# A change to a kernel

A Trainium2 kernel in raw Bass. Each change is traced through the code before it is run; then its result is given, and at the end why.

## The inputs

From the reference program:

~~~python
kernel_name = 'mk_seq_preln_d2_jaxref_r8_2521b6'
~~~

The reference program's inputs, by name, type and shape:

~~~text
L0_attn_x: float32 [2, 1024, 128]
L0_attn_w_qkv: float32 [384, 128]
L0_attn_w_proj: float32 [128, 128]
L0_attn_b_proj: float32 [128]
L0_attn_w_dwc: float32 [128, 3]
L0_attn_b_dwc: float32 [128]
L0_ffn_router_w: float32 [8, 128]
L0_ffn_w1: float32 [8, 128, 512]
L0_ffn_w2: float32 [8, 512, 128]
L1_attn_Wa: float32 [128, 128]
L1_attn_Wx: float32 [128, 128]
L1_attn_ba: float32 [128]
L1_attn_bx: float32 [128]
L1_attn_Lam: float32 [128]
L1_ffn_router_scale: float32 [128]
L1_ffn_router_w: float32 [128, 8]
L1_ffn_gating_w: float32 [8, 2, 256, 128]
L1_ffn_linear_w: float32 [8, 256, 128]
L1_ffn_per_expert_scale: float32 [8]
~~~

## The kernel

This version passes the check below. Parts that the changes do not touch are left out, as marked.

~~~python
import concourse.bass as bass
from concourse import mybir
from contextlib import ExitStack
BATCH, SEQ, CH = 2, 1024, 128
TOKENS = BATCH * SEQ
P = 128
TILES = TOKENS // P
# ... lines 8 to 13 stand in the diff
LN_EPS = 1e-5
RMS_EPS = 1e-6
EXPERTS, TOP = 8, 2
HID0, HID1 = 512, 256
SLOT_TILES = TOKENS * TOP // P + EXPERTS - 1
# ... lines 19 to 24 left out
CHUNK = 1024
WCOLS = EXPERTS * (HID0 + HID0 + 2 * HID1 + HID1)
CHUNKS = WCOLS // CHUNK
CHUNKS0 = EXPERTS * 2 * HID0 // CHUNK
# ... lines 29 to 31 left out
def two_layers(nc, x, wqkv, wproj, cols, rows, wpack, wa, wx, out, upto=99):
    f32, f32r, i32, u32 = mybir.dt.float32, mybir.dt.float32r, mybir.dt.int32, mybir.dt.uint32
    ALU, ACT, AX = mybir.AluOpType, mybir.ActivationFunctionType, mybir.AxisListType
# ... lines 35 to 40 left out
    with ctx:
        def sb(name, shape, dt=f32):
            return ctx.enter_context(nc.sbuf_tensor(name, shape, dt))
        def sem(name):
            return ctx.enter_context(nc.semaphore(name))
        X = sb("X", [P, TILES, CH])
        XN = sb("XN", [P, TILES, CH])
        XNT = sb("XNT", [P, GROUPS, GT])
        BQ = sb("BQ", [P, 2, GROUPS, GT])
        O = sb("O", [P, BATCH, SEQ + 2])
        PBF = sb("PBF", [P, TOP * TILES * XW])
        PB = PBF[:, :].rearrange("p (k t c) -> p k t c", k=TOP, t=TILES)
# ... lines 53 to 61 left out
        COLS = sb("COLS", [P, C_END])
        ROWS = sb("ROWS", [1, CH + EXPERTS])
# ... lines 64 to 70 stand in the diff
        PAD = sb("PAD", [P, XW])
        IOTA8 = sb("IOTA8", [P, EXPERTS])
        EBASE = sb("EBASE", [P, EXPERTS])
# ... lines 74 to 81 left out
        MV = sb("MV", [P, 4, TILES, 2])
        VE = sb("VE", [P, 5, TILES])
# ... lines 84 to 102 stand in the diff
        TE = sb("TE", [P, 2, SLOT_TILES * EXPERTS])
        TR = sb("TR", [P, 3, SLOT_TILES])
# ... lines 105 to 117 left out
        bank = [ctx.enter_context(nc.psum_tensor(f"bank{i}", [P, 512], f32)) for i in range(8)]
        Q, K = BQ[:, 0], BQ[:, 1]
# ... lines 120 to 125 stand in the diff
                at += low * UP_COLS
                return W[:, at:at + CHUNK]
            pairs = W[:, 2 * at:2 * (at + CHUNK)].rearrange("p (n two c) -> p n two c", two=2, c=CH)
            return pairs[:, :, low, :]
        def chunk(c):
            at = (c if c < CHUNKS0 else c - CHUNKS0) * CHUNK
            raw = RAW[:, c % 2, :]
            return raw if at < UP_COLS else raw.rearrange("p (n c) -> p n c", c=CH)
        s = {}
# ... lines 135 to 149 stand in the diff
        NCONST = 0
# ... lines 151 to 179 left out
        def _(sp):
# ... lines 181 to 207 left out
            done = {1: "x1a", 2: "x1a", 3: "res_0", 4: "xc"}.get(upto, "res_1")
            for g in range(GROUPS):
                sp.wait_ge(s[done], g + 1)
# ... lines 211 to 213 left out
        def pool_rstd(pool, l, g):
            sl = slice(g * TG, (g + 1) * TG)
# ... lines 216 to 231 stand in the diff
                        PB[:, k, t, :], None, bounds_check=XROWS - 1, oob_is_err=False
                    ).then_inc(s[f"scat_{l}"], 16)
        def pool_ffn(pool, l):
# ... lines 235 to 248 left out
            for u in range(3):
                send(slice(u, u + 1), u, u + 1, None)
# ... lines 251 to 260 stand in the diff
            c = [0]
            def const(ins, wait=True):
                c[0] += 1
                ins.then_inc(s["const"], 1)
                if wait:
                    pool.wait_ge(s["const"], c[0])
# ... lines 267 to 287 stand in the diff
            const(g_.memset(EPSC[:, :], FOCUS_EPS), False)
            const(g_.iota(IOTA8[:, :], pattern=[[1, EXPERTS]], base=0, channel_multiplier=0,
# ... lines 290 to 298 left out
            def low(n, end=CHUNKS0):
                for _ in range(n):
                    k = wl[0]
                    if k >= end:
                        return
                    wl[0] += 1
                    pool.wait_ge(s["whi"], k + 1)
                    g_.tensor_tensor(part(k, 1), chunk(k), part(k, 0).bitcast(f32), ALU.subtract
                                     ).then_inc(s["wlo"], 1)
            pool.wait_ge(s["bias"], 1)
            for g in range(GROUPS):
                pool.wait_ge(s["norm"], TG * (g + 1))
# ... lines 311 to 363 stand in the diff
            F = HID0 if l == 0 else HID1
            def first(u, n):
# ... lines 366 to 376 left out
            def high(u, n, old):
                act.wait_ge(s["ht"], B + n)
                if old is not None:
                    act.wait_ge(s["y"], B + old)
                act_copy(act, HH[u][:, 0:F], bank[4 + u][:, 0:F], "hh")
# ... lines 382 to 413 left out
        def _(act):
            a_ = nc.scalar
# ... lines 416 to 421 left out
            def high(n, end=CHUNKS0):
                for _ in range(n):
                    k = wh[0]
                    if k >= end:
                        return
                    wh[0] += 1
                    act.wait_ge(s[f"wraw{k % 2}"], 16 * (k // 2 + 1))
                    act_copy(act, part(k, 0), chunk(k), "whi")
# ... lines 430 to 447 left out
            def attention_out(g):
                act.wait_ge(s["oT_ps"], g + 1)
                act_copy(act, O[:, g // 2, 1 + (g % 2) * GT:1 + (g % 2 + 1) * GT], v_bank[g][:, :],
                         "o")
            turned(0)
            for g in range(GROUPS):
# ... lines 454 to 507 stand in the diff
                if ln is not None:
# ... lines 509 to 541 stand in the diff
            up_h, up_l = (W[:, i * UP_COLS:(i + 1) * UP_COLS].rearrange("p (e n) -> p e n", e=EXPERTS)
# ... lines 543 to 573 left out
            def down(u, n, old):
# ... lines 575 to 580 left out
                for k in range(nk):
                    ks = slice(k * P, (k + 1) * P)
# ... lines 583 to 620 left out
        def _(pe):
# ... lines 622 to 682 left out
            def output(g):
                pe.wait_ge(s["o"], 2 * (g // 2) + 2)
                pe.wait_ge(s["wk"], 3)
# ... lines 686 to 691 stand in the diff
                        at = first + t * P + k
                        last = mm(bank[g % 2][:, t * P:(t + 1) * P], O[:, b, at:at + P], WK[:, k, :],
                                  start=(k == 0), stop=(k == 2))
                last.then_inc(s["proj"], 1)
# ... lines 696 to 713 left out
            attend(2)
# ... lines 715 to 733 stand in the diff
                pe.wait_ge(s["wawx"], 32)
                for g in range(GROUPS):
                    if g >= 2:
                        pe.wait_ge(s["t3"], g - 1)
                    transposes(pe, bank[g % 2], lambda t: XN[:, g * TG + t, :], g, 2, "t3_ps")
                    pe.wait_ge(s["t3"], g + 1)
                    if g >= 2:
                        pe.wait_ge(s["i"], g - 1)
# ... lines 742 to 756 stand in the diff
                nc.vector.bn_stats(ST[:, l, t], src(t)).then_inc(s["stats"], 1)
            for t in range(g * TG, (g + 1) * TG):
                v.wait_ge(s["stats"], l * TILES + t + 1)
                nc.vector.bn_aggr(MV[:, l, t], ST[:, l, t]).then_inc(s["aggr"], 1)
            v.wait_ge(s["aggr"], l * TILES + TG * (g + 1))
            sl = slice(g * TG, (g + 1) * TG)
            nc.vector.tensor_scalar_add(VE[:, l, sl], MV[:, l, sl, 1], LN_EPS).then_inc(s["ve"], 1)
        def ln_norm(v, l, g, src, dst):
            v.wait_ge(s["rstd"], l * GROUPS + g + 1)
# ... lines 766 to 774 stand in the diff
                v.wait_ge(s[f"chain_{l}"], chain[0])
# ... lines 776 to 842 stand in the diff
                link(V.tensor_tensor(pr[:, :, 4:5], pr[:, :, 4:5], pr[:, :, 6:7], ALU.mult))
                link(V.tensor_scalar(pr[:, :, 6:7], pr[:, :, 6:7], -1.0, 1.0, ALU.mult, ALU.add))
                link(V.tensor_tensor(pr[:, :, 4:5], pr[:, :, 4:5], pr[:, :, 6:7], ALU.add))
# ... lines 846 to 870 stand in the diff
            link(V.tensor_copy(CNT[:, l, 0], CNTI[:, l, 2]))
            link(V.tensor_tensor_scan(CNT[:, l, 1], ONES[:, 0:EXPERTS], CNT[:, l, 0], 0.0, ALU.mult, ALU.add))
            full = [P, SLOT_TILES, EXPERTS]
# ... lines 874 to 884 left out
        def dve_ffn(v, l):
# ... lines 886 to 933 left out
                weigh((u + 1) % 3, tile(last + u - 2), last + u - 1)
# ... lines 935 to 946 stand in the diff
            xrow = lambda t: X[:, t, :]
            v.wait_ge(s["small"], 32)
            v.wait_ge(s["const"], NC_TOTAL)
            V.tensor_scalar_mul(BD[:, :], ONES[:, :], COLS[:, C_BDWC:C_BDWC + 1]).then_inc(s["bd"], 1)
# ... lines 951 to 956 left out
            def features(g):
# ... lines 958 to 968 left out
                full = [P, TG, HEADS, HD]
# ... lines 970 to 977 left out
            def attended(g):
# ... lines 979 to 988 left out
            def projected(g):
                v.wait_ge(s["proj"], g + 1)
                v.wait_ge(s["xb"], g + 1)
                V.tensor_tensor(X[:, g * TG:(g + 1) * TG, :],
                                bank[g % 2][:, :].rearrange("p (t c) -> p t c", t=TG),
                                X[:, g * TG:(g + 1) * TG, :], ALU.add).then_inc(s["x1a"], 1)
# ... lines 995 to 997 left out
            def norm(g):
# ... lines 999 to 1018 left out
            features(3)
# ... lines 1020 to 1068 stand in the diff
                    V.tensor_tensor(K[:, g], K[:, g], XN[:, g * TG:(g + 1) * TG].rearrange("p t c -> p (t c)"),
                                    ALU.mult).then_inc(s["bt"], 1)
                    v.wait_ge(s["bt"], g + 1)
                    v.wait_ge(s["at"], g + 1)
                    if g:
                        v.wait_ge(s["yscan"], g)
                    b, first = g // 2, 1 + (g % 2) * GT
                    V.tensor_tensor_scan(O[:, b, first:first + GT], Q[:, g], K[:, g],
                                         0.0 if g % 2 == 0 else O[:, b, first - 1:first],
                                         ALU.mult, ALU.add).then_inc(s["yscan"], 1)
                def added(g):
                    v.wait_ge(s["yT"], g + 1)
# ... lines 1081 to 1098 stand in the diff
    import numpy as np
# ... lines 1100 to 1112 left out
def kernel(**inputs):
# ... lines 1114 to 1121 left out
    out = nc.dram_tensor("out_0", (BATCH, SEQ, CH), _mybir.dt.float32, kind="ExternalOutput").ap()
    two_layers(nc, *args, out, upto=UPTO)
    r = _run(nc, [{f"in_{n}": laid[n] for n in _INS}], core_ids=[0])
    return r.results[0]["out_0"]
UPTO = 5
~~~

## The check

Each version is built for the chip and then run in the instruction-level simulator with its race detector on. The run must end, and the outputs must be finite and agree with the reference within bounds. A version can fail by a data race, a semaphore race, a deadlock, NaN or inf, wrong values, a read of memory that it has not written, or a refusal by the build. The simulator fills memory that was never written with NaN and refuses most reads of bytes that still belong to an earlier tile. The race detector takes semaphore waits and drains, with what follows from them, as order. Queue order serves between TensorE's matmuls and transposes, except in the row-tile case below; on another engine it does not order a compute instruction's write after an earlier compute instruction's read, whatever the distance. It also counts as data races, when nothing orders them, two engines on one PSUM bank and 32-partition quadrant, reads included; two matmuls from different row tiles of one tiling mode into one bank and quadrant; and two Pool instructions in which different Q7 cores both read or both write the same 16 partitions, the cores being counted from each operand's start partition. A wait on an engine's compute instruction covers its earlier compute instructions. Most reads of SBUF or PSUM bytes last written under another tensor's name are refused, padding included.

## Change 1, to the kernel above

~~~diff
--- before.py
+++ after.py
@@ -8,6 +8,8 @@
 TG = 4
 GROUPS = TILES // TG
 GT = TG * P
+BT = TILES // BATCH
+BG = GROUPS // BATCH
 HEADS = 16
 HD = CH // HEADS
 FOCUS_EPS = 1e-6
@@ -64,7 +66,8 @@
         BIAS = sb("BIAS", [P, CH + EXPERTS])
         BD = sb("BD", [P, P])
         IDENT = sb("IDENT", [P, P])
-        UPPER = sb("UPPER", [P, P])
+        NLOWER = sb("NLOWER", [P, P])
+        RESET = sb("RESET", [P, EXPERTS, BT])
         ONES = sb("ONES", [P, P])
         HEADM = sb("HEADM", [P, P])
         NEGHALF = sb("NEGHALF", [P, TG])
@@ -84,19 +87,18 @@
         RSTD = sb("RSTD", [P, 5, TILES])
         ALAM = sb("ALAM", [P, 1])
         RSC = sb("RSC", [P, EXPERTS])
-        SSQ = sb("SSQ", [P, TILES])
-        SQJ = sb("SQJ", [P, 2, CH])
+        RMS = sb("RMS", [P, TILES])
         LG = sb("LG", [P, 2, TILES, EXPERTS])
         V8 = sb("V8", [P, 2, TILES, 8])
         I8 = sb("I8", [P, 2, TILES, 8], u32)
         IF = sb("IF", [P, 2, TILES, TOP])
-        OH = sb("OH", [P, 2, TILES, TOP * EXPERTS])
-        M = sb("M", [P, 2, TILES, EXPERTS])
-        MC = sb("MC", [P, 2, TILES + 1, EXPERTS])
+        OH = sb("OH", [P, 2, TILES, TOP, EXPERTS])
+        M = sb("M", [P, 2, BATCH, EXPERTS, BT])
+        MC = sb("MC", [P, 2, BATCH, EXPERTS, BT])
         EX = sb("EX", [P, 2, TILES, 8])
         PR = sb("PR", [P, 2, TILES, 8])
-        SP8 = sb("SP8", [P, 2, TG, EXPERTS])
-        SPP = sb("SPP", [P, 2, TG, TOP * EXPERTS])
+        SP8 = sb("SP8", [P, 2, BT, EXPERTS])
+        SPP = sb("SPP", [P, 2, BT, TOP, EXPERTS])
         SL = sb("SL", [P, 2, TILES, TOP], i32)
         CNT = sb("CNT", [P, 2, 4, EXPERTS])
         CNTI = sb("CNTI", [P, 2, 3, EXPERTS], i32)
@@ -120,6 +122,9 @@
         v_bank = [bank[3], bank[7]] * 2
         num_bank = [bank[6], bank[4]] * 2
         den_bank = [bank[2], bank[1], bank[2], bank[5]]
+        turn_bank = [[bank[0], bank[1], bank[3], bank[7]], [bank[0], bank[1]] * 2]
+        logit_bank = [[bank[6], bank[2]], [bank[2], bank[3]]]
+        rank_bank = [[bank[4], bank[5]], [bank[4], bank[5]]]
         def part(c, low):
             at = (c if c < CHUNKS0 else c - CHUNKS0) * CHUNK
             if at < UP_COLS:
@@ -135,15 +140,15 @@
         names = """x0 x1 x2 x3 wqkv wproj small wawx const dest wraw0 wraw1 whi wlo dumped out
           xnT_ps xnT q k v rq rk q2 k2 q3 k3 s3 r3 vr kv kvb
           num rden ot oT_ps o proj xb x1a bias_ps bias wk bd rsc alam
-          t3_ps t3 r_ps i_ps r i e t2 om sq at ix bt yscan yT xc""".split()
+          t3_ps t3 r_ps i_ps r i e t2 sq at msq ix bt yscan yT xc""".split()
         for n in names:
             s[n] = sem("s_" + n)
         for n in """stats aggr ve rstd norm xs0 xs1 xs2 xt xh xl h1 gel h ht hh hl y ys yo0 yo1 yo2
               meta sent yrow ylo ysfree""".split():
             s[n] = sem("s_" + n)
         for l in range(2):
-            for n in """nT_ps nT logit_ps lg exps ex sel rank_ps slot row scat count_ps padrow pads table
-              ssq mse rms sum
+            for n in """nT_ps nT logit_ps lg exps ex sel rank_ps slot row copy scat padrow pads table
+              mse rms sum
               yl0 yl1 yl2 yl3 res chain""".split():
                 s[f"{n}_{l}"] = sem(f"s_{n}_{l}")
         block = ctx.enter_context(nc.Block())
@@ -216,16 +221,16 @@
             pool.wait_ge(s["ve"], l * GROUPS + g + 1)
             nc.gpsimd.tensor_tensor(RSTD[:, l, sl], VE[:, l, sl], NEGHALF[:, :], ALU.pow
                                     ).then_inc(s["rstd"], 1)
-        def pool_route(pool, l, g):
-            if l == 1:
-                pool.wait_ge(s["mse_1"], g + 1)
-                sl = slice(g * TG, (g + 1) * TG)
-                nc.gpsimd.tensor_tensor(RSTD[:, 4, sl], VE[:, 4, sl], NEGHALF[:, :], ALU.pow
-                                        ).then_inc(s["rms_1"], 1)
-        def pool_scatter(pool, l, g):
-            pool.wait_ge(s[f"slot_{l}"], g + 1)
-            pool.wait_ge(s[f"row_{l}"], g + 1)
-            for t in range(g * TG, (g + 1) * TG):
+        def pool_rms(pool, b):
+            sl = slice(b * BT, (b + 1) * BT)
+            pool.wait_ge(s["mse_1"], b + 1)
+            nc.gpsimd.tensor_tensor(RSTD[:, 4, sl], VE[:, 4, sl],
+                                    NEGHALF[:, 0:1].to_broadcast([P, BT]), ALU.pow).then_inc(s["rms_1"], 1)
+        def pool_scatter(pool, l, b, tiles):
+            pool.wait_ge(s[f"slot_{l}"], b + 1)
+            pool.wait_ge(s[f"row_{l}"], b + 1)
+            pool.wait_ge(s[f"copy_{l}"], b + 1)
+            for t in range(b * BT + tiles.start, b * BT + tiles.stop):
                 for k in range(TOP):
                     nc.gpsimd.indirect_dma_start(
                         slots_d[l][:, :], bass.IndirectOffsetOnAxis(SL[:, l, t, k:k + 1], 0),
@@ -251,10 +256,9 @@
             with pool.Fori(1, SLOT_TILES // 3) as i:
                 for u in range(3):
                     send(bass.ds(i * 3 + u, 1), u, i * 3 + (u + 1), i * 16)
-        def pool_combine(pool, l):
-            for g in range(GROUPS):
-                pool.wait_ge(s[f"yl{g}_{l}"], 16 * TOP)
-                nc.gpsimd.tensor_tensor(Q[:, g], Q[:, g], K[:, g], ALU.add).then_inc(s[f"sum_{l}"], 1)
+        def pool_sum(pool, l, g):
+            pool.wait_ge(s[f"yl{g}_{l}"], 16 * TOP)
+            nc.gpsimd.tensor_tensor(Q[:, g], Q[:, g], K[:, g], ALU.add).then_inc(s[f"sum_{l}"], 1)
         @block.gpsimd
         def _(pool):
             g_ = nc.gpsimd
@@ -267,21 +271,21 @@
             const(g_.memset(NEGHALF[:, :], -0.5), False)
             const(g_.memset(ONES[:, :], 1.0), False)
             const(g_.memset(IDENT[:, :], 0.0), False)
-            const(g_.memset(UPPER[:, :], 1.0), False)
+            const(g_.memset(NLOWER[:, :], -1.0), False)
+            const(g_.memset(RESET[:, :, :], 1.0), False)
             const(g_.memset(HEADM[:, :], 1.0), False)
             const(g_.memset(PAD[:, :], 0.0))
             const(g_.affine_select(out=IDENT[:, :], in_=IDENT[:, :], compare_op=ALU.not_equal, fill=1.0,
                                    base=0, pattern=[[-1, P]], channel_multiplier=1), False)
-            const(g_.affine_select(out=UPPER[:, :], in_=UPPER[:, :], compare_op=ALU.is_gt, fill=0.0,
-                                   base=0, pattern=[[1, P]], channel_multiplier=-1), False)
+            const(g_.affine_select(out=NLOWER[:, :], in_=NLOWER[:, :], compare_op=ALU.is_ge, fill=0.0,
+                                   base=0, pattern=[[-1, P]], channel_multiplier=1), False)
+            const(g_.memset(RESET[:, :, 0:1], 0.0), False)
             hm = HEADM[:, :].rearrange("p (h d) -> p h d", d=HD)
             const(g_.affine_select(out=hm, in_=hm, compare_op=ALU.is_ge, fill=0.0,
                                    base=0, pattern=[[-HD, HEADS], [0, HD]], channel_multiplier=1))
             const(g_.affine_select(out=hm, in_=hm, compare_op=ALU.is_ge, fill=0.0,
                                    base=HD - 1, pattern=[[HD, HEADS], [0, HD]], channel_multiplier=-1), False)
             const(g_.memset(PAD[:, CH:CH + 1].bitcast(i32), NO_ROW), False)
-            for l in range(2):
-                const(g_.memset(MC[:, l, 0, :], 0.0), False)
             for b in range(BATCH):
                 const(g_.memset(O[:, b, 0:1], 0.0), False)
                 const(g_.memset(O[:, b, SEQ + 1:SEQ + 2], 0.0), False)
@@ -311,53 +315,61 @@
                 g_.tensor_tensor(X[:, g * TG:(g + 1) * TG, :], X[:, g * TG:(g + 1) * TG, :],
                                  BIAS[:, 0:CH].unsqueeze(1).to_broadcast([P, TG, CH]), ALU.add
                                  ).then_inc(s["xb"], 1)
-            low(CHUNKS0)
+                low(1)
+            if upto < 2:
+                low(CHUNKS0)
             if upto >= 2:
+                low(1)
+                pool_rstd(pool, 1, 0)
+                pool_rstd(pool, 1, 1)
                 pool.wait_ge(s["o"], GROUPS)
                 g_.iota(PB[:, :, :, CH:CH + 1].rearrange("p k t a -> p k (t a)").bitcast(i32),
                         pattern=[[TOKENS, TOP], [P, TILES]], base=0, channel_multiplier=1).then_inc(s["dest"], 1)
-                for g in range(GROUPS):
-                    pool_rstd(pool, 1, g)
-                    if g == 1:
-                        pool.wait_ge(s["dest"], 1)
-                    if g >= 1:
-                        pool_scatter(pool, 0, g - 1)
-                pool_scatter(pool, 0, GROUPS - 1)
+                low(CHUNKS0)
+                pool_rstd(pool, 1, 2)
+                pool_rstd(pool, 1, 3)
+                pool.wait_ge(s["dest"], 1)
+                for b in range(BATCH):
+                    pool_scatter(pool, 0, b, range(BT))
             if upto >= 3:
                 pool_ffn(pool, 0)
-                pool_combine(pool, 0)
+                if upto == 3:
+                    for g in range(GROUPS):
+                        pool_sum(pool, 0, g)
             if upto >= 4:
-                pool.wait_ge(s["y"], SLOT_TILES)
-                low(CHUNKS, CHUNKS)
-                for g in range(GROUPS):
-                    pool_rstd(pool, 2, g)
+                pool_sum(pool, 0, 0)
+                for g in range(1, GROUPS):
+                    pool_sum(pool, 0, g)
+                    pool_rstd(pool, 2, g - 1)
+                pool_rstd(pool, 2, GROUPS - 1)
                 for g in range(GROUPS):
                     pool.wait_ge(s["i"], g + 1)
                     g_.tensor_tensor(K[:, g], K[:, g], XNT[:, g], ALU.mult).then_inc(s["ix"], 1)
             if upto >= 5:
+                pool_rstd(pool, 3, 0)
+                pool_rstd(pool, 3, 1)
+                pool_rms(pool, 0)
+                pool_rstd(pool, 3, 2)
+                pool_rstd(pool, 3, 3)
+                pool_scatter(pool, 1, 0, range(0, 2))
+                pool_rms(pool, 1)
+                pool_scatter(pool, 1, 0, range(2, BT))
+                pool_scatter(pool, 1, 1, range(BT))
+                pool_ffn(pool, 1)
                 for g in range(GROUPS):
-                    pool_rstd(pool, 3, g)
-                    pool_route(pool, 1, g)
-                    if g >= 1:
-                        pool_scatter(pool, 1, g - 1)
-                pool_scatter(pool, 1, GROUPS - 1)
-                pool_ffn(pool, 1)
-                pool_combine(pool, 1)
+                    pool_sum(pool, 1, g)
         def act_copy(act, dst, src, sm):
             nc.scalar.activation(dst, src, ACT.Copy).then_inc(s[sm], 1)
-        def act_route(act, l, g):
+        def act_turned(act, l, g):
             act.wait_ge(s[f"nT_ps_{l}"], g + 1)
-            act_copy(act, XNT[:, g], bank[g % 2][:, :], f"nT_{l}")
-            if l == 1:
-                for t in range(g * TG, (g + 1) * TG):
-                    act.wait_ge(s["norm"], 3 * TILES + t + 1)
-                    if t >= 2:
-                        act.wait_ge(s["ssq_1"], t - 1)
-                    nc.scalar.activation(SQJ[:, t % 2], PB[:, 0, t, 0:CH], ACT.Square,
-                                         accum_out=SSQ[:, t:t + 1]).then_inc(s["ssq_1"], 1)
-        def act_exps(act, l, g):
-            sl = slice(g * TG, (g + 1) * TG)
-            act.wait_ge(s[f"exps_{l}"], g + 1)
+            act_copy(act, XNT[:, g], turn_bank[l][g][:, :], f"nT_{l}")
+        def act_second(act, l, b):
+            sl = slice(b * BT, (b + 1) * BT)
+            act.wait_ge(s["norm"], (2 * l + 1) * TILES + BT * (b + 1))
+            act_copy(act, PB[:, 1, sl, 0:CH], PB[:, 0, sl, 0:CH], f"copy_{l}")
+        def act_exps(act, l, b):
+            sl = slice(b * BT, (b + 1) * BT)
+            act.wait_ge(s[f"exps_{l}"], b + 1)
             nc.scalar.activation(EX[:, l, sl], EX[:, l, sl], ACT.Exp).then_inc(s[f"ex_{l}"], 1)
         def act_ffn(act, l):
             B, RB = l * SLOT_TILES, l * 16 * (SLOT_TILES // 3)
@@ -454,54 +466,77 @@
                 if g + 1 < GROUPS:
                     turned(g + 1)
                 squares(g)
+                if g < 2:
+                    high(1)
+            high(1)
+            attention_out(0)
+            attention_out(1)
+            high(1)
+            attention_out(2)
+            high(1)
+            attention_out(3)
+            if upto < 2:
+                high(CHUNKS0)
+            if upto >= 2:
+                act_turned(act, 0, 0)
+                act_turned(act, 0, 1)
+                act_second(act, 0, 0)
                 high(1)
-            for g in range(GROUPS):
-                attention_out(g)
-                high(1)
-            high(CHUNKS0)
-            if upto >= 2:
-                for g in range(GROUPS):
-                    act_route(act, 0, g)
-                    if g >= 1:
-                        act_exps(act, 0, g - 1)
-                act_exps(act, 0, GROUPS - 1)
+                act_exps(act, 0, 0)
+                high(CHUNKS0)
+                act_turned(act, 0, 2)
+                act_turned(act, 0, 3)
+                act_second(act, 0, 1)
+                act_exps(act, 0, 1)
             if upto >= 3:
                 act_ffn(act, 0)
             if upto >= 4:
                 act.wait_ge(s["y"], SLOT_TILES)
-                high(CHUNKS, CHUNKS)
+                high(2, CHUNKS)
                 act.wait_ge(s["small"], 32)
                 a_.activation(ALAM[:, :], COLS[:, C_LAM:C_LAM + 1], ACT.Sigmoid).then_inc(s["alam"], 1)
-                for g in range(GROUPS):
+                def gates(g):
                     act.wait_ge(s["t3_ps"], g + 1)
                     act_copy(act, XNT[:, g], bank[g % 2][:, :], "t3")
-                    if g == 0:
-                        act.wait_ge(s["res_0"], GROUPS)
+                    act.wait_ge(s["res_0"], g + 1)
                     act.wait_ge(s["r_ps"], g + 1)
                     a_.activation(Q[:, g], bank[2 + g % 2][:, :], ACT.Sigmoid,
                                   bias=COLS[:, C_BA:C_BA + 1]).then_inc(s["r"], 1)
                     act.wait_ge(s["i_ps"], g + 1)
                     a_.activation(K[:, g], bank[4 + g % 2][:, :], ACT.Sigmoid,
                                   bias=COLS[:, C_BX:C_BX + 1]).then_inc(s["i"], 1)
-                act.wait_ge(s["alam"], 1)
-                for g in range(GROUPS):
-                    act.wait_ge(s["r"], g + 1)
-                    a_.activation(Q[:, g], Q[:, g], ACT.Exp, scale=-float(np.log(8.0))).then_inc(s["e"], 1)
-                for g in range(GROUPS):
-                    act.wait_ge(s["at"], g + 1)
-                    act.wait_ge(s["t3_ps"], GROUPS)
-                    a_.activation(XN[:, g * TG:(g + 1) * TG], Q[:, g].rearrange("p (t c) -> p t c", t=TG),
-                                  ACT.Square).then_inc(s["t2"], 1)
-                for g in range(GROUPS):
-                    act.wait_ge(s["om"], g + 1)
-                    a_.activation(XN[:, g * TG:(g + 1) * TG], XN[:, g * TG:(g + 1) * TG],
-                                  ACT.Sqrt).then_inc(s["sq"], 1)
+                def decay(groups):
+                    for g in groups:
+                        act.wait_ge(s["r"], g + 1)
+                        a_.activation(Q[:, g], Q[:, g], ACT.Exp, scale=-float(np.log(8.0))).then_inc(s["e"], 1)
+                    act.wait_ge(s["alam"], 1)
+                    for g in groups:
+                        act.wait_ge(s["e"], g + 1)
+                        a_.activation(XN[:, g * TG:(g + 1) * TG], Q[:, g].rearrange("p (t c) -> p t c", t=TG),
+                                      ACT.Square, scale=ALAM[:, :]).then_inc(s["t2"], 1)
+                    for g in groups:
+                        act.wait_ge(s["t2"], g + 1)
+                        a_.activation(XN[:, g * TG:(g + 1) * TG], XN[:, g * TG:(g + 1) * TG],
+                                      ACT.Sqrt, scale=-1.0, bias=ONES[:, 0:1]).then_inc(s["sq"], 1)
+                gates(0)
+                gates(1)
+                decay((0, 1))
+                gates(2)
+                gates(3)
+                decay((2, 3))
+                high(2, CHUNKS)
+            if upto == 4:
+                high(CHUNKS, CHUNKS)
             if upto >= 5:
-                for g in range(GROUPS):
-                    act_route(act, 1, g)
-                    if g >= 1:
-                        act_exps(act, 1, g - 1)
-                act_exps(act, 1, GROUPS - 1)
+                act_turned(act, 1, 0)
+                act_turned(act, 1, 1)
+                act_second(act, 1, 0)
+                act_exps(act, 1, 0)
+                act_turned(act, 1, 2)
+                act_turned(act, 1, 3)
+                act_second(act, 1, 1)
+                act_exps(act, 1, 1)
+                high(CHUNKS, CHUNKS)
                 act_ffn(act, 1)
         def transposes(pe, dst, src, g, ln, sm_out):
             for t in range(TG):
@@ -509,33 +544,34 @@
                     pe.wait_ge(s["norm"], ln * TILES + g * TG + t + 1)
                 last = nc.tensor.transpose(dst[:, t * P:(t + 1) * P], src(t), IDENT[:, :])
             last.then_inc(s[sm_out], 1)
-        def pe_route(pe, l, g):
-            if g >= 2:
-                pe.wait_ge(s[f"nT_{l}"], g - 1)
-            transposes(pe, bank[g % 2], lambda t: PB[:, 0, g * TG + t, 0:CH], g, 2 * l + 1,
-                       f"nT_ps_{l}")
-        def pe_logits(pe, l, g):
-            pe.wait_ge(s[f"nT_{l}"], g + 1)
+        def pe_turn(pe, l, g):
+            if l == 1 and g >= 2:
+                pe.wait_ge(s["nT_1"], g - 1)
+            transposes(pe, turn_bank[l][g], lambda t: PB[:, 0, g * TG + t, 0:CH], g, 2 * l + 1, f"nT_ps_{l}")
+        def pe_logits(pe, l, b):
             if l == 1:
                 pe.wait_ge(s["rsc"], 1)
-            if g >= 2:
-                pe.wait_ge(s[f"lg_{l}"], g - 1)
             rw = COLS[:, C_R0:C_R0 + EXPERTS] if l == 0 else RSC[:, :]
-            for t in range(TG):
-                last = nc.tensor.matmul(bank[2 + g % 2][:, t * EXPERTS:(t + 1) * EXPERTS],
-                                        XNT[:, g, t * P:(t + 1) * P], rw, start=True, stop=True)
+            for g in range(b * BG, (b + 1) * BG):
+                pe.wait_ge(s[f"nT_{l}"], g + 1)
+                for t in range(TG):
+                    at = ((g % BG) * TG + t) * EXPERTS
+                    last = nc.tensor.matmul(logit_bank[l][b][:, at:at + EXPERTS], XNT[:, g, t * P:(t + 1) * P],
+                                            rw, start=True, stop=True)
             last.then_inc(s[f"logit_ps_{l}"], 1)
-        def pe_rank(pe, l, g):
-            pe.wait_ge(s[f"sel_{l}"], g + 1)
-            if g >= 2:
-                pe.wait_ge(s[f"slot_{l}"], g - 1)
-            o = bank[4 + g % 2][:, 0:TG * EXPERTS]
-            nc.tensor.matmul(o, UPPER[:, :], M[:, l, g * TG:(g + 1) * TG, :], start=True, stop=False)
-            nc.tensor.matmul(o, ONES[:, :], MC[:, l, g * TG:(g + 1) * TG, :], start=False, stop=True
-                             ).then_inc(s[f"rank_ps_{l}"], 1)
-            if g == GROUPS - 1:
-                nc.tensor.matmul(bank[6][:, 0:EXPERTS], ONES[:, :], MC[:, l, TILES, :], start=True, stop=True
-                                 ).then_inc(s[f"count_ps_{l}"], 1)
+        def pe_rank(pe, l, b):
+            pe.wait_ge(s[f"sel_{l}"], b + 1)
+            o = rank_bank[l][b][:, 0:BT * EXPERTS].rearrange("p (t e) -> p t e", e=EXPERTS)
+            nc.tensor.matmul(o, NLOWER[:, :], M[:, l, b].rearrange("p e t -> p t e"), start=True, stop=False)
+            last = nc.tensor.matmul(o, ONES[:, :], MC[:, l, b].rearrange("p e t -> p t e"), start=False, stop=(b == 0))
+            if b == 1:
+                before = MC[:, l, 0, :, BT - 1]
+                nc.tensor.matmul(o, ONES[:, :], before.unsqueeze(1).to_broadcast([P, BT, EXPERTS]),
+                                 start=False, stop=True)
+                n = rank_bank[l][b][:, BT * EXPERTS:(BT + 1) * EXPERTS]
+                nc.tensor.matmul(n, ONES[:, :], before, start=True, stop=False)
+                last = nc.tensor.matmul(n, ONES[:, :], MC[:, l, 1, :, BT - 1], start=False, stop=True)
+            last.then_inc(s[f"rank_ps_{l}"], 1)
         def pe_ffn(pe, l):
             B, RB = l * SLOT_TILES, l * 16 * (SLOT_TILES // 3)
             F = HID0 if l == 0 else HID1
@@ -686,6 +722,8 @@
                 pe.wait_ge(s["xnT"], GROUPS)
                 if g >= 2:
                     pe.wait_ge(s["x1a"], g - 1)
+                    if upto >= 2:
+                        pe.wait_ge(s["nT_0"], g - 1)
                 b, first = g // 2, (g % 2) * GT
                 for t in range(TG):
                     for k in range(3):
@@ -715,19 +753,18 @@
             attend(3)
             turn_out(2)
             turn_out(3)
+            if upto >= 2:
+                pe_turn(pe, 0, 0)
+                pe_turn(pe, 0, 1)
+                pe_logits(pe, 0, 0)
             output(2)
             output(3)
-            def routing(l):
-                pe_route(pe, l, 0)
-                for g in range(GROUPS):
-                    pe_logits(pe, l, g)
-                    if g + 1 < GROUPS:
-                        pe_route(pe, l, g + 1)
-                    pe_rank(pe, l, g)
             if upto >= 2:
-                pe.wait_ge(s["proj"], GROUPS)
-                pe.wait_ge(s["x1a"], GROUPS)
-                routing(0)
+                pe_rank(pe, 0, 0)
+                pe_turn(pe, 0, 2)
+                pe_turn(pe, 0, 3)
+                pe_logits(pe, 0, 1)
+                pe_rank(pe, 0, 1)
             if upto >= 3:
                 pe_ffn(pe, 0)
             if upto >= 4:
@@ -742,15 +779,29 @@
                     mm(bank[2 + g % 2][:, :], WA[:, :], XNT[:, g], start=True, stop=True).then_inc(s["r_ps"], 1)
                     mm(bank[4 + g % 2][:, :], WX[:, :], XNT[:, g], start=True, stop=True).then_inc(s["i_ps"], 1)
                 pe.wait_ge(s["ys"], SLOT_TILES)
-                for g in range(GROUPS):
+                pe.wait_ge(s["r"], GROUPS)
+                pe.wait_ge(s["i"], GROUPS)
+                def scanned(g):
                     pe.wait_ge(s["yscan"], g + 1)
                     if g >= 2:
                         pe.wait_ge(s["xc"], g - 1)
                     b, first = g // 2, 1 + (g % 2) * GT
                     transposes(pe, bank[6 + g % 2], lambda t: O[:, b, first + t * P:first + (t + 1) * P], g,
                                None, "yT")
+                scanned(0)
+                scanned(1)
+                if upto >= 5:
+                    pe_turn(pe, 1, 0)
+                    pe_turn(pe, 1, 1)
+                    pe_logits(pe, 1, 0)
+                scanned(2)
+                scanned(3)
             if upto >= 5:
-                routing(1)
+                pe_rank(pe, 1, 0)
+                pe_turn(pe, 1, 2)
+                pe_turn(pe, 1, 3)
+                pe_logits(pe, 1, 1)
+                pe_rank(pe, 1, 1)
                 pe_ffn(pe, 1)
         def ln_stats(v, l, g, src):
             for t in range(g * TG, (g + 1) * TG):
@@ -766,9 +817,18 @@
             for t in range(g * TG, (g + 1) * TG):
                 nc.vector.tensor_scalar(dst(t), src(t), MV[:, l, t, 0:1], RSTD[:, l, t:t + 1],
                                         ALU.subtract, ALU.mult).then_inc(s["norm"], 1)
-        def dve_route(v, l, g, chain):
+        def dve_mse(v, b):
+            sl = slice(b * BT, (b + 1) * BT)
+            v.wait_ge(s["rstd"], 3 * GROUPS + BG * (b + 1))
+            ve = VE[:, 4, sl]
+            nc.vector.tensor_tensor(ve, MV[:, 3, sl, 1], RSTD[:, 3, sl], ALU.mult).then_inc(s["msq"], 1)
+            v.wait_ge(s["msq"], 2 * b + 1)
+            nc.vector.tensor_tensor(ve, ve, RSTD[:, 3, sl], ALU.mult).then_inc(s["msq"], 1)
+            v.wait_ge(s["msq"], 2 * b + 2)
+            nc.vector.tensor_scalar_add(ve, ve, RMS_EPS).then_inc(s["mse_1"], 1)
+        def dve_route(v, l, b, chain):
             V = nc.vector
-            sl = slice(g * TG, (g + 1) * TG)
+            sl = slice(b * BT, (b + 1) * BT)
             def link(ins):
                 chain[0] += 1
                 ins.then_inc(s[f"chain_{l}"], 1)
@@ -776,67 +836,57 @@
             def plain(ins):
                 chain[0] += 1
                 ins.then_inc(s[f"chain_{l}"], 1)
-            v.wait_ge(s["norm"], (2 * l + 1) * TILES + TG * (g + 1))
-            V.tensor_copy(PB[:, 1, sl, 0:CH], PB[:, 0, sl, 0:CH]).then_inc(s[f"chain_{l}"], 1)
-            chain[0] += 1
-            logit = bank[2 + g % 2][:, 0:TG * EXPERTS].rearrange("p (t e) -> p t e", e=EXPERTS)
-            if l == 1:
-                v.wait_ge(s["ssq_1"], TG * (g + 1))
-                V.tensor_scalar(VE[:, 4, sl], SSQ[:, sl], 1.0 / CH, RMS_EPS, ALU.mult, ALU.add
-                                ).then_inc(s["mse_1"], 1)
-                v.wait_ge(s["rms_1"], g + 1)
-                link(V.tensor_scalar_mul(SSQ[:, sl], RSTD[:, 4, sl], float(np.float32(CH) ** np.float32(-0.5))))
-                v.wait_ge(s[f"logit_ps_{l}"], g + 1)
-                V.tensor_tensor(LG[:, l, sl], logit, SSQ[:, sl].unsqueeze(2).to_broadcast([P, TG, EXPERTS]),
-                                ALU.mult).then_inc(s[f"lg_{l}"], 1)
-            else:
-                v.wait_ge(s[f"logit_ps_{l}"], g + 1)
-                V.tensor_copy(LG[:, l, sl], logit).then_inc(s[f"lg_{l}"], 1)
-            v.wait_ge(s[f"lg_{l}"], g + 1)
-            for t in range(g * TG, (g + 1) * TG):
+            logit = logit_bank[l][b][:, 0:BT * EXPERTS].rearrange("p (t e) -> p t e", e=EXPERTS)
+            v.wait_ge(s[f"logit_ps_{l}"], b + 1)
+            V.tensor_copy(LG[:, l, sl], logit).then_inc(s[f"lg_{l}"], 1)
+            v.wait_ge(s[f"lg_{l}"], b + 1)
+            for t in range(b * BT, (b + 1) * BT):
                 plain(V.max(V8[:, l, t], LG[:, l, t]))
             v.wait_ge(s[f"chain_{l}"], chain[0])
-            for t in range(g * TG, (g + 1) * TG):
+            for t in range(b * BT, (b + 1) * BT):
                 plain(V.max_index(I8[:, l, t], V8[:, l, t], LG[:, l, t]))
-            V.tensor_tensor(EX[:, l, sl], V8[:, l, sl], V8[:, l, sl, 0:1].to_broadcast([P, TG, 8]), ALU.subtract
-                            ).then_inc(s[f"exps_{l}"], 1)
             v.wait_ge(s[f"chain_{l}"], chain[0])
             link(V.tensor_copy(IF[:, l, sl], I8[:, l, sl, 0:TOP]))
-            for k in range(TOP):
-                plain(V.tensor_tensor(OH[:, l, sl, k * EXPERTS:(k + 1) * EXPERTS],
-                                      IOTA8[:, :].unsqueeze(1).to_broadcast([P, TG, EXPERTS]),
-                                      IF[:, l, sl, k:k + 1].to_broadcast([P, TG, EXPERTS]), ALU.is_equal))
-            v.wait_ge(s[f"chain_{l}"], chain[0])
-            link(V.tensor_tensor(M[:, l, sl], OH[:, l, sl, 0:EXPERTS], OH[:, l, sl, EXPERTS:], ALU.add))
-            for t in range(g * TG, (g + 1) * TG):
-                if t % TG < TG - 1:
-                    link(V.tensor_tensor(MC[:, l, t + 1], MC[:, l, t], M[:, l, t], ALU.add))
-                else:
-                    V.tensor_tensor(MC[:, l, t + 1], MC[:, l, t], M[:, l, t], ALU.add).then_inc(s[f"sel_{l}"], 1)
-            v.wait_ge(s[f"sel_{l}"], g + 1)
-        def dve_slots(v, l, g, chain):
+            full = [P, BT, TOP, EXPERTS]
+            link(V.tensor_tensor(OH[:, l, sl], IOTA8[:, :].unsqueeze(1).unsqueeze(1).to_broadcast(full),
+                                 IF[:, l, sl].unsqueeze(3).to_broadcast(full), ALU.is_equal))
+            link(V.tensor_tensor(M[:, l, b].rearrange("p e t -> p t e"), OH[:, l, sl, 0], OH[:, l, sl, 1], ALU.add))
+            flat = "p e t -> p (e t)"
+            V.tensor_tensor_scan(MC[:, l, b].rearrange(flat), RESET[:, :, :].rearrange(flat),
+                                 M[:, l, b].rearrange(flat), 0.0, ALU.mult, ALU.add
+                                 ).then_inc(s[f"sel_{l}"], 1)
+            less = V.tensor_tensor(EX[:, l, sl], V8[:, l, sl], V8[:, l, sl, 0:1].to_broadcast([P, BT, 8]),
+                                   ALU.subtract)
+            if l == 0:
+                less.then_inc(s["exps_0"], 1)
+            else:
+                plain(less)
+                v.wait_ge(s["rms_1"], b + 1)
+                link(V.tensor_scalar_mul(RMS[:, sl], RSTD[:, 4, sl], float(np.float32(CH) ** np.float32(-0.5))))
+                V.tensor_tensor(EX[:, l, sl], EX[:, l, sl], RMS[:, sl].unsqueeze(2).to_broadcast([P, BT, 8]),
+                                ALU.mult).then_inc(s["exps_1"], 1)
+        def dve_slots(v, l, b, chain):
             V = nc.vector
-            sl = slice(g * TG, (g + 1) * TG)
+            sl = slice(b * BT, (b + 1) * BT)
             def link(ins):
                 chain[0] += 1
                 ins.then_inc(s[f"chain_{l}"], 1)
                 v.wait_ge(s[f"chain_{l}"], chain[0])
-            v.wait_ge(s[f"rank_ps_{l}"], g + 1)
-            rank = bank[4 + g % 2][:, 0:TG * EXPERTS].rearrange("p (t e) -> p t e", e=EXPERTS)
-            sp8, spp = SP8[:, g % 2], SPP[:, g % 2]
-            link(V.tensor_tensor(sp8, rank, EBASE[:, :].unsqueeze(1).to_broadcast([P, TG, EXPERTS]), ALU.add))
-            for k in range(TOP):
-                ks = slice(k * EXPERTS, (k + 1) * EXPERTS)
-                link(V.tensor_tensor(spp[:, :, ks], sp8, OH[:, l, sl, ks], ALU.mult))
+            v.wait_ge(s[f"rank_ps_{l}"], b + 1)
+            rank = rank_bank[l][b][:, 0:BT * EXPERTS].rearrange("p (t e) -> p t e", e=EXPERTS)
+            sp8, spp = SP8[:, b], SPP[:, b]
+            full = [P, BT, TOP, EXPERTS]
+            link(V.tensor_tensor(sp8, rank, EBASE[:, :].unsqueeze(1).to_broadcast([P, BT, EXPERTS]), ALU.add))
+            link(V.tensor_tensor(spp, sp8.unsqueeze(2).to_broadcast(full), OH[:, l, sl], ALU.mult))
             with nc.allow_low_precision(reason="whole numbers below 2**24: exact"):
-                V.tensor_reduce(SL[:, l, sl], spp.rearrange("p t (k e) -> p t k e", e=EXPERTS), AX.X, ALU.add
-                                ).then_inc(s[f"slot_{l}"], 1)
-            v.wait_ge(s[f"ex_{l}"], g + 1)
+                V.tensor_reduce(SL[:, l, sl], spp, AX.X, ALU.add).then_inc(s[f"slot_{l}"], 1)
+            v.wait_ge(s[f"ex_{l}"], b + 1)
             pr = PR[:, l, sl]
+            two = [P, BT, TOP]
             link(V.tensor_reduce(pr[:, :, 0:1], EX[:, l, sl], AX.X, ALU.add))
             link(V.reciprocal(pr[:, :, 1:2], pr[:, :, 0:1]))
             prob = pr[:, :, 2:4]
-            link(V.tensor_tensor(prob, EX[:, l, sl, 0:TOP], pr[:, :, 1:2].to_broadcast([P, TG, TOP]), ALU.mult))
+            link(V.tensor_tensor(prob, EX[:, l, sl, 0:TOP], pr[:, :, 1:2].to_broadcast(two), ALU.mult))
             link(V.tensor_tensor(pr[:, :, 4:5], prob[:, :, 0:1], prob[:, :, 1:2], ALU.add))
             if l == 1:
                 link(V.tensor_scalar(pr[:, :, 6:7], pr[:, :, 4:5], 0.0, None, ALU.is_gt))
@@ -846,25 +896,22 @@
             link(V.reciprocal(pr[:, :, 5:6], pr[:, :, 4:5]))
             wt = PB[:, :, sl, CH + 1:CH + 2].rearrange("p k t a -> p t (k a)")
             if l == 0:
-                V.tensor_tensor(wt, prob, pr[:, :, 5:6].to_broadcast([P, TG, TOP]), ALU.mult
-                                ).then_inc(s[f"row_{l}"], 1)
+                V.tensor_tensor(wt, prob, pr[:, :, 5:6].to_broadcast(two), ALU.mult).then_inc(s["row_0"], 1)
             else:
-                link(V.tensor_tensor(prob, prob, pr[:, :, 5:6].to_broadcast([P, TG, TOP]), ALU.mult))
-                v.wait_ge(s["slot_1"], g + 1)
-                for k in range(TOP):
-                    ks = slice(k * EXPERTS, (k + 1) * EXPERTS)
-                    link(V.tensor_tensor(spp[:, :, ks], OH[:, l, sl, ks],
-                                         BIAS[:, CH:].unsqueeze(1).to_broadcast([P, TG, EXPERTS]), ALU.mult))
-                link(V.tensor_reduce(pr[:, :, 6:8], spp.rearrange("p t (k e) -> p t k e", e=EXPERTS), AX.X, ALU.add))
-                V.tensor_tensor(wt, prob, pr[:, :, 6:8], ALU.mult).then_inc(s[f"row_{l}"], 1)
+                link(V.tensor_tensor(prob, prob, pr[:, :, 5:6].to_broadcast(two), ALU.mult))
+                v.wait_ge(s["slot_1"], b + 1)
+                link(V.tensor_tensor(spp, OH[:, l, sl],
+                                     BIAS[:, CH:].unsqueeze(1).unsqueeze(1).to_broadcast(full), ALU.mult))
+                link(V.tensor_reduce(pr[:, :, 6:8], spp, AX.X, ALU.add))
+                V.tensor_tensor(wt, prob, pr[:, :, 6:8], ALU.mult).then_inc(s["row_1"], 1)
         def dve_table(v, l, chain):
             V = nc.vector
             def link(ins):
                 chain[0] += 1
                 ins.then_inc(s[f"chain_{l}"], 1)
                 v.wait_ge(s[f"chain_{l}"], chain[0])
-            v.wait_ge(s[f"count_ps_{l}"], 1)
-            n = bank[6][:, 0:EXPERTS]
+            v.wait_ge(s[f"rank_ps_{l}"], BATCH)
+            n = rank_bank[l][1][:, BT * EXPERTS:(BT + 1) * EXPERTS]
             V.tensor_tensor(CNTI[:, l, 0], n, EBASE[:, :], ALU.add).then_inc(s[f"padrow_{l}"], 1)
             link(V.tensor_scalar_add(CNTI[:, l, 1], n, float(P - 1)))
             link(V.tensor_single_scalar(CNTI[:, l, 2], CNTI[:, l, 1], P.bit_length() - 1, ALU.logical_shift_right))
@@ -935,12 +982,11 @@
             hlow(2, last + 3)
             for u in (1, 2):
                 weigh(u, tile(last + u), last + u + 1)
-        def dve_residual(v, l):
-            for g in range(GROUPS):
-                v.wait_ge(s[f"sum_{l}"], g + 1)
-                sl = slice(g * TG, (g + 1) * TG)
-                nc.vector.tensor_tensor(X[:, sl], X[:, sl], Q[:, g].rearrange("p (t c) -> p t c", t=TG), ALU.add
-                                        ).then_inc(s[f"res_{l}"], 1)
+        def dve_residual(v, l, g):
+            v.wait_ge(s[f"sum_{l}"], g + 1)
+            sl = slice(g * TG, (g + 1) * TG)
+            nc.vector.tensor_tensor(X[:, sl], X[:, sl], Q[:, g].rearrange("p (t c) -> p t c", t=TG), ALU.add
+                                    ).then_inc(s[f"res_{l}"], 1)
         @block.vector
         def _(v):
             V = nc.vector
@@ -1020,49 +1066,61 @@
             kv_block(1)
             projected(0)
             projected(1)
-            attended(2)
-            attended(3)
-            projected(2)
-            projected(3)
             pbrow = lambda t: PB[:, 0, t, 0:CH]
-            def routing(l, before):
+            def stats_in(l, g, done, n):
+                v.wait_ge(s[done], n)
+                ln_stats(v, l, g, xrow)
+            def low(first, end):
+                for k in range(first, end):
+                    v.wait_ge(s["whi"], k + 1)
+                    v.wait_ge(s["wlo"], k)
+                    V.tensor_tensor(part(k, 1), chunk(k), part(k, 0).bitcast(f32), ALU.subtract
+                                    ).then_inc(s["wlo"], 1)
+            if upto < 2:
+                attended(2)
+                attended(3)
+                projected(2)
+                projected(3)
+            if upto >= 2:
                 chain = [0]
-                before(0)
-                ln_stats(v, 2 * l + 1, 0, xrow)
-                for g in range(GROUPS):
-                    if g + 1 < GROUPS:
-                        before(g + 1)
-                        ln_stats(v, 2 * l + 1, g + 1, xrow)
-                    ln_norm(v, 2 * l + 1, g, xrow, pbrow)
-                    if g >= 1:
-                        dve_slots(v, l, g - 1, chain)
-                    dve_route(v, l, g, chain)
-                dve_slots(v, l, GROUPS - 1, chain)
-                dve_table(v, l, chain)
-            if upto >= 2:
-                v.wait_ge(s["x1a"], 2)
-                def before0(g):
-                    v.wait_ge(s["x1a"], g + 1)
-                routing(0, before0)
+                stats_in(1, 0, "x1a", 1)
+                stats_in(1, 1, "x1a", 2)
+                attended(2)
+                ln_norm(v, 1, 0, xrow, pbrow)
+                attended(3)
+                ln_norm(v, 1, 1, xrow, pbrow)
+                dve_route(v, 0, 0, chain)
+                projected(2)
+                projected(3)
+                stats_in(1, 2, "x1a", 3)
+                stats_in(1, 3, "x1a", 4)
+                dve_slots(v, 0, 0, chain)
+                ln_norm(v, 1, 2, xrow, pbrow)
+                ln_norm(v, 1, 3, xrow, pbrow)
+                dve_route(v, 0, 1, chain)
+                dve_slots(v, 0, 1, chain)
+                dve_table(v, 0, chain)
             if upto >= 3:
                 dve_ffn(v, 0)
-                dve_residual(v, 0)
+                if upto == 3:
+                    for g in range(GROUPS):
+                        dve_residual(v, 0, g)
             if upto >= 4:
-                v.wait_ge(s["res_0"], 1)
-                ln_stats(v, 2, 0, xrow)
+                v.wait_ge(s["y"], SLOT_TILES)
+                low(CHUNKS0, CHUNKS0 + 2)
+                def norm3(g):
+                    ln_norm(v, 2, g, xrow, lambda t: XN[:, t, :])
                 for g in range(GROUPS):
-                    if g + 1 < GROUPS:
-                        v.wait_ge(s["res_0"], g + 2)
-                        ln_stats(v, 2, g + 1, xrow)
-                    ln_norm(v, 2, g, xrow, lambda t: XN[:, t, :])
-                v.wait_ge(s["alam"], 1)
-                for g in range(GROUPS):
+                    dve_residual(v, 0, g)
+                    stats_in(2, g, "res_0", g + 1)
+                    if g >= 1:
+                        norm3(g - 1)
+                norm3(GROUPS - 1)
+                def carried(g):
+                    v.wait_ge(s["alam"], 1)
                     v.wait_ge(s["e"], g + 1)
+                    v.wait_ge(s["t2"], g + 1)
                     V.tensor_scalar_mul(Q[:, g], Q[:, g], ALAM[:, :]).then_inc(s["at"], 1)
-                for g in range(GROUPS):
-                    v.wait_ge(s["t2"], g + 1)
-                    V.tensor_scalar(XN[:, g * TG:(g + 1) * TG], XN[:, g * TG:(g + 1) * TG], -1.0, 1.0,
-                                    ALU.mult, ALU.add).then_inc(s["om"], 1)
                 def recurrence(g):
                     v.wait_ge(s["sq"], g + 1)
                     v.wait_ge(s["ix"], g + 1)
@@ -1081,18 +1139,47 @@
                     V.tensor_tensor(X[:, g * TG:(g + 1) * TG, :],
                                     bank[6 + g % 2][:, :].rearrange("p (t c) -> p t c", t=TG),
                                     X[:, g * TG:(g + 1) * TG, :], ALU.add).then_inc(s["xc"], 1)
+                carried(0)
+                carried(1)
+                recurrence(0)
+                recurrence(1)
+            if upto == 4:
+                carried(2)
+                carried(3)
+                for g in (2, 3):
+                    recurrence(g)
                 for g in range(GROUPS):
-                    recurrence(g)
-                if upto == 4:
-                    for g in range(GROUPS):
-                        added(g)
+                    added(g)
+                low(CHUNKS0 + 2, CHUNKS)
             if upto >= 5:
-                def before1(g):
-                    added(g)
-                    v.wait_ge(s["xc"], g + 1)
-                routing(1, before1)
+                chain = [0]
+                added(0)
+                stats_in(3, 0, "xc", 1)
+                added(1)
+                stats_in(3, 1, "xc", 2)
+                ln_norm(v, 3, 0, xrow, pbrow)
+                ln_norm(v, 3, 1, xrow, pbrow)
+                dve_mse(v, 0)
+                carried(2)
+                carried(3)
+                recurrence(2)
+                recurrence(3)
+                dve_route(v, 1, 0, chain)
+                added(2)
+                stats_in(3, 2, "xc", 3)
+                added(3)
+                stats_in(3, 3, "xc", 4)
+                dve_slots(v, 1, 0, chain)
+                ln_norm(v, 3, 2, xrow, pbrow)
+                ln_norm(v, 3, 3, xrow, pbrow)
+                dve_mse(v, 1)
+                dve_route(v, 1, 1, chain)
+                dve_slots(v, 1, 1, chain)
+                dve_table(v, 1, chain)
+                low(CHUNKS0 + 2, CHUNKS)
                 dve_ffn(v, 1)
-                dve_residual(v, 1)
+                for g in range(GROUPS):
+                    dve_residual(v, 1, g)
 NC_TOTAL = 21
 _INS = ["x", "wqkv", "wproj", "cols", "rows", "wpack", "wa", "wx"]
 def layout(i):
~~~

### Trace

1. Hunks in order.
- Constants: BT = 8, BG = 2.
- Buffers: UPPER becomes NLOWER. RESET, RMS and a transposed M/MC are new. OH, SP8 and SPP are reshaped. SQJ goes.
- Bank tables: `turn_bank`, `logit_bank`, `rank_bank`.
- Semaphores: `copy`, `msq` in; `om`, `ssq`, `count_ps` out.
- Pool: scatter and rms per batch, constants, reordered `low`, sums, rstd.
- ACT: second copy, exps, `decay`, moved `high`.
- PE: transposes, logits and ranks per batch, interleaved with `output` and `scanned`.
- DVE: mse from variance, routing per batch, `low` for layer 1, interleaved phases.

2. Constants. Does NC_TOTAL = 21 still hold? Two MC memsets go; `memset(RESET..., 1.0)` and `memset(RESET[:, :, 0:1], 0.0)` come, so the count stays 21. The zeroing overlaps the first memset, but `const(g_.memset(PAD[:, :], 0.0))` waits for every earlier count in between. SBUF change in bytes: -64 (MC) +256 (SP8) +512 (SPP) +256 (RESET) -1024 (SQJ), about -64, so space is no issue.

3. Rank arithmetic. NLOWER[p,i] keeps -1 where p-i >= 0. The scan uses RESET = 0 at t=0 of each expert, so MC is the inclusive count over t within the batch. Rank = sum_p MC[t] - sum_{p>=i} M[t], which is all earlier tiles plus the rows p<i of tile t. For b=1, `before` = MC of batch 0 at t=7 is added by broadcast. The total n adds both last columns. These agree with the old exclusive rank and count.

4. Accumulation bits. In bank 5, group o (columns 0..63) takes its three matmuls, then n (64..71) starts with start=True. The Trainium skill's PSUM page says such a start clears bits of the whole bank, not data; o is already complete, so nothing is lost. The eight logit matmuls in a bank are each single, so the same holds.

5. Operands. `full = [P, BT, TOP, EXPERTS]` gives three free dims per operand; the skill describes tensor_tensor as taking three 3-D patterns, with the partition separate. The strided `p e t -> p t e` moving operand steps within partitions only. Each DVE instruction has at most one PSUM input (`rank`, `n`). These are legal.

6. Banks in layer 0. `pe_turn(0,0)` writes bank 0 after norm 17; that DVE norm follows `projected(0)`, bank 0's reader. Bank 1 is likewise covered by `projected(1)`. `output(2)` overwrites bank 0 after `nT_0` >= 1, ACT's read; `output(3)` after 2. Logits b=0 use bank 6, last read as numerator by attended(2), which precedes `ln_norm(v, 1, 0...)` on DVE. Bank 4, used by rank b=0, was numerator 3, read in attended(3) before `sel_0` 1. Banks 3 and 7 were read by attention_out(2) and (3), and output waits o >= 4. Bank 2 and bank 5 readers also precede. No pair is left open here.

7. Startup cycle: could Pool, ACT, PE and DVE wait round? ACT does highs 0,1 in its loop, 2 before attention_out(0), 3 after attention_out(1), 4 after attention_out(2). Pool does lows 0..3 inside the bias loop, then low 4 (whi 5), then `pool_rstd(1,0)`. DVE needs that rstd after attended(2). attention_out(2) needs turn_out(2), which needs only attended(2). Then rstd arrives, attended(3) runs, turn_out(3), attention_out(3), o = 4. Low 2 releases raw slot 0 for high 4. The chain advances.

8. Later in layer 0. ACT's high 5 needs low 3 (wlo 4), done. act_exps(0,0) needs `exps_0` from dve_route, which needs only logits. PE then does output(2), output(3), rank 0; DVE does projected(2), (3), then slots 0. ACT's highs 6 and 7 need wlo 5 and 6, which Pool supplies after its iota. This drains.

9. PB written early. Does `ln_norm(v, 1, 0, xrow, pbrow)` overwrite something attention still reads under PBF? Its rstd wait implies whi 5, hence attention_out(2), hence PE through attend(3). Only group 3's final output remains. Lines 53-61, which would show views of PBF, are left out, so this cannot be closed fully. The iota still waits o >= GROUPS, and the ACT second copy comes after attention_out(3).

10. Scatter inputs. PB half 0 comes from DVE, half 1 from ACT (`copy_l` waited), index from `slot_l`, weight from `row_l`, dest from `dest`. For b=1, `copy_0` >= 2. Total DMAs stay 32 per layer. In layer 1, ranges 0..1, 2..7, 8..15 cover all tiles.

11. Weight chunks. CHUNKS = 14. Could shared increments of `wlo` race? Pool ends at 8; DVE's `v.wait_ge(s["wlo"], k)` orders its ninth after that. Highs 8,9 and lows 8,9 follow y >= SLOT_TILES. Highs 10,11 need lows 8,9. Highs 12,13 need lows 10,11, issued after dve_slots(1,1) and dve_table(1); act_exps(1,1), an input of dve_slots(1,1), precedes those highs on ACT. The SP issue order is left out.

12. Gates and decay. `gates(g)` waits `res_0` g+1, so DVE has read Q[g] and Pool's sum has read K[g]. Square reads Q after e, writes XN[g] after t3_ps g+1 (PE's read of XN). `carried` waits t2 before scaling Q in place, which protects Square's read. Values: (alam·e)², then sqrt(1 - that) through scale -1 and bias ONES; equal to before. ALAM is waited on by ACT itself.

13. Pool ix loops through all four groups before rstd(3,0). Its i 3 and i 4 need gates(2), (3), which need PE's g=2,3; those depend on no DVE recurrence. recurrence(0) has ix 1. Closed without a cycle.

14. Layer 1. scanned(0),(1) feed added(0),(1), norm 56, turns, logits in bank 2 (r GROUPS waited). recurrence(2),(3) precede dve_route(1,0) on DVE, while PE issues logits before scanned(2). Pool supplies rms 1 before it blocks; rstd(3,2),(3,3) precede scatter, and dve_mse(1) finds rstd 16. XNT[0], XNT[1] are overwritten after norm 49 and 53, later than recurrence(1), which waited ix 2; XNT[2],[3] after recurrence(3).

15. Values of layer 1. mse = var·rstd², the mean square of a normalised row, plus RMS_EPS; the old code summed squares. Logits are now unscaled, but the scale is positive per token, so the top two hold, and EX is multiplied by RMS before Exp. The steps are ordered by waits, among them those on `msq`, `chain_1` and `rms_1`. Differences are rounding.

16. SPP reuse. `v.wait_ge(s["slot_1"], b + 1)` guards the overwrite after the reduce; across layers later chain waits cover it. dve_table reads n in bank 5 after rank_ps 2, and writes CNTI as before.

17. Weighing: no printed line yields a certain fault. The riskiest new access is the early PB write, ordered behind attend(3) by `pool_rstd` after `low(1)`, with unseen PBF views the remaining doubt; the unseen SP order ranks next, as a possible hang. The forecast is a pass.

Verdict before the run: it passes the check (chance of passing: 82 in 100).

### Result

The version passed the check.

## Why change 1 passed

A near version deadlocked:

~~~text
DeadlockException: Deadlock detected!
simulate(): machine quiescent with 30 timeline(s) still parked — deadlock:
  core 0 I-1088: parked on SemWait { wait: SyncWait { sync_type: semaphore, id: 134, ant_name: Some("s_ot"), wait_mode: sem_ge_imm, wait_value: Some(4), wait_reg: None }, receive_overhead_ns: 12 }
  core 0 I-2039: parked on SemWait { wait: SyncWait { sync_type: semaphore, id: 165, ant_name: Some("s_rstd"), wait_mode: sem_ge_imm, wait_value: Some(5), wait_reg: None }, receive_overhead_ns: 7 }
[cut]
~~~

From that version to this one:

~~~diff
--- before.py
+++ after.py
@@ -320,5 +320,5 @@
                 low(CHUNKS0)
             if upto >= 2:
-                low(2)
+                low(1)
                 pool_rstd(pool, 1, 0)
                 pool_rstd(pool, 1, 1)
@@ -1211,3 +1211,3 @@
     r = _run(nc, [{f"in_{n}": laid[n] for n in _INS}], core_ids=[0])
     return r.results[0]["out_0"]
-UPTO = 3
+UPTO = 5
~~~

The most fragile place is Pool's `low(1)` just before `pool_rstd(pool, 1, 0)`. By then Pool has split chunks 0 to 3 in its bias loop, so this call takes k = 4 and runs `pool.wait_ge(s["whi"], k + 1)`, that is `whi` >= 5. ACT's fifth `high` stands after `attention_out(2)` and before `attention_out(3)`. That needs only group 2's turned output, and DVE's `attended(2)` precedes `ln_norm(v, 1, 0, xrow, pbrow)`. Pool goes on, `rstd` reaches 5, and DVE reaches `attended(3)`.

The near version has `low(2)`, so Pool also waits for `whi` >= 6. The sixth `high` follows `attention_out(3)`, which needs `oT_ps` 4, hence `turn_out(3)`, hence `attended(3)`. On DVE that stands behind `ln_norm`, whose wait is `l * GROUPS + g + 1` = 5. Pool issues that rstd only after the wait: a closed cycle. The message prints two of its links: `s_rstd` at 5 (DVE) and `s_ot` at 4 (likely PE in `turn_out(3)`, whose body is left out). Pool's and ACT's parks are in the cut part.

The rule comes from the code: each engine's stream blocks at its own wait. `UPTO`, 3 against 5, does not matter to this cycle, as both take the `upto >= 2` path.

On a chip. No chip run of this version is shown, and a pass in the simulator leaves that open.

The trace in hindsight. The forecast was right. Step 7 decided it: low 4 against whi 5, with the fifth high ahead of attention_out(3), is the margin of one that the near version loses. Step 17 ranked the PB write as riskiest instead.

Step 8 is false in "highs 6 and 7 need wlo 5 and 6, which Pool supplies after its iota": wlo 5 comes from `low(1)` before the first rstd; only wlo 6 comes after the iota.

Steps 6, 7, 9 and 11 lean on left-out lines: attended, turn_out, the PBF views and the SP order. The pass settles for the checker the PB overwrite, the SP order as a hang, and the four-dimensional operands of step 5.

To carry over. When work that waits on another engine's counter is moved ahead of a result a third engine needs, count which increment the wait demands and check that the increment's place in its own stream does not lie behind that result.
